# A change to a kernel

A Trainium2 kernel in Tile. Each change is traced through the code before it is run; then its result is given, and at the end why.

## The inputs

The reference program's inputs, by name, type and shape:

~~~text
x: float32 [8, 64, 256]
ctx_1024: float32 [8, 1024, 256]
L0_xattn_cos: float32 [1024, 32]
L0_xattn_sin: float32 [1024, 32]
L0_xattn_ln_lat_g: float32 [256]
L0_xattn_ln_lat_b: float32 [256]
L0_xattn_ln_ctx_g: float32 [256]
L0_xattn_ln_ctx_b: float32 [256]
L0_xattn_Wq: float32 [256, 1024]
L0_xattn_Wkv: float32 [256, 2048]
L0_xattn_Wo: float32 [1024, 256]
L0_xattn_bo: float32 [256]
L0_attn_Wqk: float32 [256, 512]
L0_attn_bqk: float32 [512]
L0_attn_Wgate: float32 [256, 16]
L0_attn_bgate: float32 [16]
L0_attn_Wproj: float32 [256, 256]
L0_attn_bproj: float32 [256]
L0_ffn_gate_w: float32 [256, 8]
L0_ffn_w1: float32 [8, 256, 512]
L0_ffn_b1: float32 [8, 512]
L0_ffn_ln1_g: float32 [8, 512]
L0_ffn_ln1_b: float32 [8, 512]
L0_ffn_w2: float32 [8, 512, 256]
L0_ffn_b2: float32 [8, 256]
L0_ffn_ln_g: float32 [256]
L0_ffn_ln_b: float32 [256]
L1_xattn_Wq: float32 [256, 256]
L1_xattn_bq: float32 [256]
L1_xattn_Wk: float32 [256, 256]
L1_xattn_bk: float32 [256]
L1_xattn_Wv: float32 [256, 256]
L1_xattn_bv: float32 [256]
L1_xattn_Wo: float32 [256, 256]
L1_xattn_bo: float32 [256]
L1_attn_lmlg: float32 [256]
L1_attn_theta: float32 [256]
L1_attn_last_conv_init: float32 [256]
L1_attn_ln_w: float32 [256]
L1_attn_ln_b: float32 [256]
L1_attn_w1: float32 [256, 1024]
L1_attn_b1: float32 [1024]
L1_attn_w2: float32 [1024, 256]
L1_attn_b2: float32 [256]
L1_ffn_W1: float32 [8, 256, 1024]
L1_ffn_b1: float32 [8, 1024]
L1_ffn_W2: float32 [8, 1024, 256]
L1_ffn_b2: float32 [8, 256]
L1_ffn_gate_W: float32 [256, 8]
L1_ffn_shared_W: float32 [256, 256]
L1_ffn_shared_b: float32 [256]
L1_ffn_gamma: float32 [256]
L1_ffn_beta: float32 [256]
~~~

## The kernel

This version passes the check below. Parts that the changes do not touch are left out, as marked.

~~~python
from contextlib import ExitStack
import numpy as np
import concourse.bass as bass
import concourse.tile as tile
from concourse import mybir
from concourse.masks import make_identity
F32 = mybir.dt.float32
FR = mybir.dt.float32r
H = mybir.dt.float16
I32 = mybir.dt.int32
U32 = mybir.dt.uint32
AF = mybir.ActivationFunctionType
ALU = mybir.AluOpType
AX = mybir.AxisListType
PS = bass.MemoryType.PSUM
B, N, D, S = 8, 64, 256, 1024
NT = 4
EPS = 1e-5
E11 = float(np.float32(np.exp(11.0)))
EM11 = float(np.float32(np.exp(-11.0)))
_PP = {}
_ncol = 0
# ... lines 23 to 28 left out
NPP = _ncol
_RR = {n: i for i, n in enumerate(("x0_bo", "a0_bkn", "a0_bp", "f0_g2", "f0_b2", "x1_bo", "a1_b2",
                                   "f1_sb", "f1_gam", "f1_bet"))}
NRR = len(_RR)
class K:
    def __init__(self, ctx, tc, a):
        self.ctx, self.tc, self.nc, self.a = ctx, tc, tc.nc, a
        self.uid = 0
        self.rrt = {}
        self.stop = None
    def pool(self, name, bufs, stack=None, space=None, side=None):
        kw = {} if space is None else {"space": space}
        if space is not bass.MemoryType.DRAM:
            kw["reuse_waits"] = "tile"
        return (stack or self.ctx).enter_context(self.tc.tile_pool(name=name, bufs=bufs, side=side, **kw))
    def t(self, pool, shape, dt, tag, bufs=None):
        self.uid += 1
        return pool.tile(shape, dt, tag=tag, name=f"{tag}_{self.uid}", bufs=bufs)
    def mm3(self, out, pairs, first=True, last=True):
        nc = self.nc
        n = len(pairs)
        for i, ((ah, al), (bh, bl)) in enumerate(pairs):
            nc.tensor.matmul(out, ah, bh, start=(first and i == 0), stop=False)
            nc.tensor.matmul(out, ah, bl, start=False, stop=False)
            nc.tensor.matmul(out, al, bh, start=False, stop=(last and i == n - 1))
    def rsqrt(self, pool, y, var, k):
        v = self.nc.vector
        w = self.t(pool, [128, 4, k], F32, f"rsq{k}")
        ve, vh, t = w[:, 0], w[:, 1], w[:, 2]
        v.tensor_scalar(ve, var, EPS, None, ALU.add)
        v.tensor_scalar(t.bitcast(I32), ve.bitcast(I32), 1, None, ALU.arith_shift_right)
        v.tensor_scalar(y.bitcast(I32), t.bitcast(I32), -1.0, float(0x5F3759DF), ALU.mult, ALU.add)
        v.tensor_scalar(vh, ve, -0.5, None, ALU.mult)
        for _ in range(3):
            v.tensor_tensor(t, y, y, ALU.mult)
            v.tensor_tensor(t, t, vh, ALU.mult)
            v.scalar_tensor_tensor(y, t, 1.5, y, ALU.add, ALU.mult)
    def ln(self, pool, out, x, dim=D):
        v = self.nc.vector
        st = self.t(pool, [128, 6], F32, "lnst")
        mv = self.t(pool, [128, 2], F32, "lnmv")
        r = self.t(pool, [128, 1], F32, "lnr")
        v.bn_stats(st, x)
        v.bn_aggr(mv, st)
        self.rsqrt(pool, r, mv[:, 1:2], 1)
        v.tensor_scalar(out, x, mv[:, 0:1], r, ALU.subtract, ALU.mult)
    def ln4(self, pool, outs, xs):
        v = self.nc.vector
        n = len(xs)
        st = self.t(pool, [128, n, 6], F32, "l4st")
        mv = self.t(pool, [128, n, 2], F32, "l4mv")
        r = self.t(pool, [128, n], F32, "l4r")
        for i in range(n):
            v.bn_stats(st[:, i], xs[i])
            v.bn_aggr(mv[:, i], st[:, i])
        self.rsqrt(pool, r, mv[:, :, 1], n)
        for i in range(n):
            v.tensor_scalar(outs[i], xs[i], mv[:, i, 0:1], r[:, i:i + 1], ALU.subtract, ALU.mult)
    def pp(self, name, i=0, w=1):
        o = _PP[name][0] + i
        return self.ppt[:, o:o + w]
    def load_rr(self, pool, *names, tag=None):
        for i, n in enumerate(names):
            self.rrt[n] = self.t(pool, [128, 256], F32, f"{tag}{i}" if tag else "rr_" + n)
            self.nc.scalar.dma_start(self.rrt[n], self.a["rr"][_RR[n]].partition_broadcast(128))
    def rr(self, name):
        return self.rrt[name]
    def run(self):
        nc, tc, a = self.nc, self.tc, self.a
        cp = self.cp = self.pool("const", 1)
        self.ident = cp.tile([128, 128], F32, name="ident")
        make_identity(nc, self.ident)
        self.identh = cp.tile([128, 128], H, name="identh")
        nc.vector.tensor_copy(self.identh, self.ident)
        self.ppt = cp.tile([128, NPP], F32, name="ppt")
# ... lines 104 to 107 left out
        for t in range(NT):
            nc.sync.dma_start(a["out"][t * 128:(t + 1) * 128, :], x[t])
    def tpose_split(self, psp, tag, nat, hi, lo, col, scale=None, bias=None, tmp=None, ftag="tps_f"):
        nc = self.nc
        ps = self.t(psp, [128, 2, 128], F32, tag)
# ... lines 113 to 124 left out
    def phase1(self):
        nc, tc, a = self.nc, self.tc, self.a
        v = nc.vector
        st = ExitStack()
        c1 = self.pool("p1c", 1, st)
        w1 = self.pool("p1w", 2, st)
        dr = self.pool("p1d", 1, st, bass.MemoryType.DRAM)
# ... lines 132 to 135 left out
        cosT = c1.tile([128, S], F32, name="cosT")
        sinT = c1.tile([128, S], F32, name="sinT")
        wkh = c1.tile([128, 4, 2, 256], FR, name="wkh")
        wkl = c1.tile([128, 4, 2, 256], FR, name="wkl")
        wvh = c1.tile([128, 2, 1024], H, name="wvh")
        wvl = c1.tile([128, 2, 1024], H, name="wvl")
        woh = c1.tile([128, 8, 256], H, name="woh")
        wol = c1.tile([128, 8, 256], H, name="wol")
        betak = c1.tile([128, 8], F32, name="betak")
        betav = c1.tile([128, 8], F32, name="betav")
        g32 = c1.tile([128, 2], F32, name="g32")
        XNh = [c1.tile([128, 258], FR, name=f"XNh{i}") for i in range(16)]
        XNl = [c1.tile([128, 256], FR, name=f"XNl{i}") for i in range(16)]
        qd = [dr.tile([B, 128, 2, 256], H, name=f"qd{g}") for g in range(4)]
        raws = {}
        def load_ctx(b):
            raw = self.t(c1, [128, 8, 256], F32, "raw")
            src = a["ctx"][b].rearrange("(c p) d -> p c d", p=128)
            for i in range(2):
                nc.sync.dma_start(raw[:, 4 * i:4 * i + 4], src[:, 4 * i:4 * i + 4])
            raws[b] = raw
        def load_w(src):
            r = self.t(w1, [128, 2, 256], F32, "sr")
            nc.scalar.dma_start(r, src)
            return r
        def load_wk(g):
            return load_w(a["x0_wk"][:, g * 256:(g + 1) * 256].rearrange("(k p) f -> p k f", p=128))
# ... lines 163 to 189 left out
        def prep_norm(b, c, mv, r):
            raw = raws[b]
            i = (b * 8 + c) % 16
            v.tensor_scalar(raw[:, c], raw[:, c], mv[:, c, 0:1], r[:, c:c + 1], ALU.subtract, ALU.mult)
        def prep_xn(b, c):
            raw = raws[b]
            i = (b * 8 + c) % 16
            nc.scalar.copy(XNh[i][:, 0:256], raw[:, c])
            nc.gpsimd.tensor_tensor(XNl[i], raw[:, c], XNh[i][:, 0:256].bitcast(F32), ALU.subtract)
        CTs = {}
        def prep_tp(b, hf, k):
            raw = raws[b]
            if k == 0:
                CTs[b, hf] = (self.t(w1, [128, 2, 512], FR, "cth", bufs=3), self.t(w1, [128, 2, 512], FR, "ctl", bufs=3))
            th, tl = CTs[b, hf]
            ps = self.t(pm, [128, 512], F32, "m")
            for c in range(4):
                nc.tensor.transpose(ps[:, c * 128:(c + 1) * 128], raw[:, hf * 4 + c, k * 128:(k + 1) * 128], self.ident)
            nc.scalar.copy(th[:, k], ps)
            v.tensor_tensor(tl[:, k], ps, th[:, k].bitcast(F32), ALU.subtract)
# ... lines 210 to 233 left out
        def kfin(u, hf):
            c0, t1 = kst.pop((u, hf))
            sl = slice(hf * 512, hf * 512 + 512)
            rs = self.t(w1, [128, 4, 512], H, "rs")
            nc.scalar.copy(rs[:, 0], c0)
            nc.scalar.copy(rs[:, 1], t1)
            nc.gpsimd.tensor_tensor(rs[:, 2], c0, rs[:, 0], ALU.subtract)
            nc.gpsimd.tensor_tensor(rs[:, 3], t1, rs[:, 1], ALU.subtract)
            for h in range(4):
                nc.sync.dma_start(KSs[u][:, h, sl], rs[h * 32:(h + 1) * 32])
        Qu = {}
        def load_q(u):
            b, g = units[u]
            Qu[u] = self.t(w1, [128, 2, 4, 64], H, "qu", bufs=3)
            nc.sync.dma_start(Qu[u].rearrange("p a h n -> p a (h n)"), qd[g][b])
        Ps = {}
        def qk(s):
            u, c2 = s // 4, s % 4
            KS, Q = KSs[u], Qu[u]
# ... lines 253 to 262 left out
        def psplit(s):
            e = Ps[s]
            ph = self.t(w1, [128, 2, 2, 128], FR, "ph", bufs=4)
            pl = self.t(w1, [128, 2, 2, 128], FR, "pl", bufs=4)
            nc.scalar.copy(ph, e)
            v.tensor_tensor(pl, e, ph.bitcast(F32), ALU.subtract)
            Ps[s] = (ph, pl)
        Os = {}
        def av(s):
            u, c2 = s // 4, s % 4
            b, g = units[u]
            if c2 == 0:
                Os[u] = [self.t(po, [128, 258], F32, f"o{pp}") for pp in range(2)]
            O = Os[u]
            ph, pl = Ps.pop(s)
            for cc in range(2):
                c = c2 * 2 + cc
                i = (b * 8 + c) % 16
                for pp in range(2):
                    nc.tensor.matmul(O[pp], ph[:, cc, pp], XNh[i], start=(c == 0), stop=False)
                    nc.tensor.matmul(O[pp][:, 0:256], ph[:, cc, pp], XNl[i], start=False, stop=False)
                    nc.tensor.matmul(O[pp], pl[:, cc, pp], XNh[i], start=False, stop=(c == 7))
        tails = {}
        def tail_a(u):
            O = Os.pop(u)
            on2 = self.t(w1, [128, 2, 256], F32, "on2")
            for pp in range(2):
                rd = self.t(w1, [128, 1], F32, "rd")
                v.reciprocal(rd, O[pp][:, 256:257])
                nc.scalar.activation(on2[:, pp], O[pp][:, 0:256], AF.Copy, scale=rd)
            tails[u] = on2
        def tail_b(u):
            on2 = tails[u]
            ps = self.t(pm, [128, 2, 2, 128], F32, "m")
            for pp in range(2):
                for k in range(2):
                    nc.tensor.transpose(ps[:, k, pp], on2[:, pp, k * 128:(k + 1) * 128], self.ident)
            oh = self.t(w1, [128, 2, 2, 128], H, "oh", bufs=1)
            ol = self.t(w1, [128, 2, 2, 128], H, "ol", bufs=1)
            nc.scalar.copy(oh, ps)
            v.tensor_tensor(ol, ps, oh, ALU.subtract)
            tails[u] = (oh, ol)
# ... lines 305 to 323 left out
        def beta(dst, j0, w):
            bp = self.t(pm, [128, 256], F32, "m")
            for k in range(2):
                nc.tensor.matmul(bp, brep[:, k], w[:, k], start=(k == 0), stop=(k == 1))
            d = self.t(w1, [128, 2, 128], F32, "e")
            v.tensor_tensor(d, bp.rearrange("p (a b) -> p a b", a=2), self.ident.unsqueeze(1).broadcast_to([128, 2, 128]), ALU.mult)
            v.tensor_reduce(dst[:, j0:j0 + 2], d, AX.X, ALU.add)
        def wk_split(g):
            w = wkr.pop(g)
            for k in range(2):
                nc.scalar.activation(wkh[:, g, k], w[:, k], AF.Copy, scale=self.pp("ctx_g", k))
                v.scalar_tensor_tensor(wkl[:, g, k], w[:, k], self.pp("ctx_g", k), wkh[:, g, k].bitcast(F32), ALU.mult, ALU.subtract)
            beta(betak, g * 2, w)
# ... lines 337 to 369 left out
        def queries(g):
            stg = self.t(w1, [128, B, 2, 4, 64], H, "KS", bufs=3)
            for h in range(4):
                wr = self.t(w1, [128, 2, 128], F32, "wqr")
                c0 = (g * 4 + h) * 128
                nc.sync.dma_start(wr, a["x0_wq"][:, c0:c0 + 128].rearrange("(k p) f -> p k f", p=128))
                wh = self.t(w1, [128, 2, 128], FR, "wqh")
                wl = self.t(w1, [128, 2, 128], FR, "wql")
                nc.scalar.copy(wh, wr)
                nc.gpsimd.tensor_tensor(wl, wr, wh.bitcast(F32), ALU.subtract)
                q = self.t(pk, [128, 8, 64], F32, "k")
                self.mm3(q, [((wh[:, k], wl[:, k]), (lth[:, k, :], ltl[:, k, :])) for k in range(2)])
                nc.scalar.copy(stg[:, :, 0, h], q)
                v.tensor_tensor(stg[:, :, 1, h], q, stg[:, :, 0, h], ALU.subtract)
            nc.sync.dma_start(qd[g].rearrange("b p a x -> p b (a x)"), stg.rearrange("p b a h n -> p b (a h n)"))
# ... lines 385 to 397 left out
        xb = []
# ... lines 399 to 403 left out
        def wv_split(q):
            wr = load_w(a["x0_wv"][:, q * 256:(q + 1) * 256].rearrange("(k p) f -> p k f", p=128))
            for k in range(2):
                o = slice(q * 256, q * 256 + 256)
                nc.scalar.activation(wvh[:, k, o], wr[:, k], AF.Copy, scale=g32[:, k:k + 1])
                v.scalar_tensor_tensor(wvl[:, k, o], wr[:, k], g32[:, k:k + 1], wvh[:, k, o], ALU.mult, ALU.subtract)
            beta(betav, q * 2, wr)
        def wo_split(q):
            wr = load_w(a["x0_wo"][q * 256:(q + 1) * 256, :].rearrange("(j p) f -> p j f", p=128))
            o = slice(q * 2, q * 2 + 2)
            nc.scalar.activation(woh[:, o], wr, AF.Copy, scale=64.0)
            v.scalar_tensor_tensor(wol[:, o], wr, 64.0, woh[:, o], ALU.mult, ALU.subtract)
# ... lines 416 to 419 left out
        NU = len(units)
# ... lines 421 to 480 left out
        return out
    def x0_out(self, pm, ot, woh, wol, xb, out):
        t = len(out)
        ps = self.t(pm, [128, 256], F32, "m")
        self.mm3(ps, [((ot[0][:, j], ot[1][:, j]), (woh[:, j], wol[:, j])) for j in range(8)])
        xt = self.t(self.xp, [128, 256], F32, f"x{t}")
        self.nc.vector.scalar_tensor_tensor(xt, ps, 1.0 / 64, xb[t], ALU.mult, ALU.add)
        out.append(xt)
# ... lines 489 to 549 left out
    def view(hl, off, a, b):
        return tuple(x[:, off:off + a * b].rearrange("p (a b) -> p a b", a=a) for x in hl)
    def small_split(self, pool, tag, shape, src, tmp=None, ttag=None):
        nc = self.nc
        raw = self.t(tmp or pool, shape, F32, ttag or tag + "r")
        nc.sync.dma_start(raw, src)
        hl = self.t(pool, [shape[0], 2] + list(shape[1:]), FR, tag)
        hi, lo = hl[:, 0], hl[:, 1]
        nc.scalar.copy(hi, raw)
        nc.gpsimd.tensor_tensor(lo, raw, hi.bitcast(F32), ALU.subtract)
        return hi, lo
    @staticmethod
    def drain(*gs):
        for g in gs:
            for _ in g:
                pass
    def phase2(self, x):
        nc, tc, a = self.nc, self.tc, self.a
        iota = self.cp.tile([128, 8], F32, name="iota8")
        nc.gpsimd.iota(iota, [[1, 8]], base=0, channel_multiplier=0, allow_small_or_imprecise_dtypes=True)
        self.iota8 = iota
        nstop = 9 if self.stop is None else int(self.stop)
        with ExitStack() as st:
            self.pA = self.pool("ps_A", 2, st, PS)
            self.ph = self.pool("ps_h", 2, st, PS)
            self.sm = self.pool("small", 2, st)
            self.R = self.pool("ring", 2, st)
            self.dr = self.pool("p2d", 1, st, bass.MemoryType.DRAM)
            skv = ExitStack()
            self.kvp = self.pool("kvp", 1, skv, side="right")
            self.kv_init()
            with ExitStack() as sa:
                self.pmm = self.pool("ps_mm", 2, sa, PS)
                if nstop >= 1:
                    with ExitStack() as s2:
                        x = self.attn0(x, s2)
                for b in range(self.KV0):
                    self.drain(self.kv(b))
                if nstop >= 2:
                    with ExitStack() as s2:
                        x = self.moe0(x, s2)
            if nstop >= 3:
                self.pmm = self.pool("ps_po", 1, st, PS)
                self.pops = self.pool("ps_ops", 1, st, PS)
                self.a1_init(st)
                x1 = Xattn1(self, st)
                xa, xb = [], []
                kvs = (p for b in range(self.KV0, B) for p in self.kv(b))
                for s, _ in enumerate(x1.run(x)):
                    for _ in range(self.KVR):
                        next(kvs, None)
                    if s == 0:
                        a1g = self.a1_half(x1.out, 0, (self.ph, "h"), (self.pops, "ops"), xa)
                    if nstop > 3 and len(x1.out) >= 2:
                        for _ in range(self.A1R):
                            next(a1g, None)
# ... lines 606 to 613 left out
                with tc.high_priority():
                    self.drain(self.a1_half(x1.out, 1, (self.pA, "A"), (self.pmm, "mm"), xb))
                    if nstop == 4:
                        return xa + xb
                for e in range(self.NB, self.NA):
                    self.drain(m1.job(e, (0,)))
                with tc.high_priority():
                    m1.pre(1, xb, self.pA, "A")
                for e in range(self.NA, 8):
                    self.drain(m1.job(e, (0, 1)))
                m1.post(0)
                for e in range(self.NA):
                    self.drain(m1.job(e, (1,)))
                m1.post(1)
                return [m1.out[t] for t in range(NT)]
            skv.close()
        return x
    KV0, KVR, NB, NA, A1R = 4, 2, 2, 4, 2
    def kv_init(self):
        a, c = self.a, self.kvp
        self.kvw = (self.small_split(c, "x1wk", [128, 2, 256], a["x1_wk"].rearrange("(k p) f -> p k f", p=128), c, "kk"),
                    self.small_split(c, "x1wv", [128, 2, 256], a["x1_wv"].rearrange("(k p) f -> p k f", p=128), c, "kk"))
        self.kd = [self.dr.tile([2, 3, 16, 8, S], H, name=f"kd{b}") for b in range(B)]
        self.vd = [self.dr.tile([2, 128, 8, 4 * 65], H, name=f"vd{b}") for b in range(B)]
    def kv(self, b):
        nc, a, w = self.nc, self.a, self.kvp
        wk, wv = self.kvw
        src = a["ctx"][b].rearrange("(c p) d -> p c d", p=128)
        for hf in range(2):
            raw = self.t(w, [128, 4, 256], F32, "raw", bufs=2)
            nc.sync.dma_start(raw, src[:, 4 * hf:4 * hf + 4])
            VS = self.t(w, [128, 4, 8, 65], H, "VS")
            nc.gpsimd.memset(VS[:, :, :, 32:33], 1.0)
            kk = self.t(w, [128, 2, 2, 512], H, "kk")
            th = self.t(w, [128, 2, 512], FR, "cth")
            tl = self.t(w, [128, 2, 512], FR, "ctl")
            for k in range(2):
                ps = self.t(self.ph, [128, 512], F32, "h")
                for cc in range(4):
                    nc.tensor.transpose(ps[:, cc * 128:(cc + 1) * 128], raw[:, cc, k * 128:(k + 1) * 128], self.ident)
                nc.scalar.copy(th[:, k], ps)
                nc.vector.tensor_tensor(tl[:, k], ps, th[:, k].bitcast(F32), ALU.subtract)
                yield
            for p in range(2):
                ps = self.t(self.ph, [128, 512], F32, "h")
                pc = slice(p * 128, p * 128 + 128)
                self.mm3(ps, [((wk[0][:, k, pc], wk[1][:, k, pc]), (th[:, k], tl[:, k])) for k in range(2)])
                nc.scalar.activation(kk[:, p, 0], ps, AF.Identity, bias=self.pp("x1_bk", p))
                nc.vector.scalar_tensor_tensor(kk[:, p, 1], ps, self.pp("x1_bk", p), kk[:, p, 0], ALU.add, ALU.subtract)
                yield
            for c2 in range(2):
                ps = self.t(self.ph, [128, 2, 256], F32, "h")
                for cc in range(2):
                    ss = slice((c2 * 2 + cc) * 128, (c2 * 2 + cc) * 128 + 128)
                    self.mm3(ps[:, cc], [((th[:, k, ss], tl[:, k, ss]), (wv[0][:, k], wv[1][:, k])) for k in range(2)])
                cb = slice(c2 * 2, c2 * 2 + 2)
                pv = ps.rearrange("p c (a b) -> p c a b", a=8)
                nc.scalar.copy(VS[:, cb, :, 0:32], pv)
                nc.vector.tensor_tensor(VS[:, cb, :, 33:65], pv, VS[:, cb, :, 0:32], ALU.subtract)
                yield
            sl = slice(hf * 512, hf * 512 + 512)
            for p in range(2):
                for j in range(3):
                    nc.sync.dma_start(self.kd[b][p, j][:, :, sl].rearrange("d q s -> q d s"), kk[:, p, j // 2])
            for q in range(2):
                nc.sync.dma_start(self.vd[b][q][:, 4 * hf:4 * hf + 4], VS[:, :, q * 4:q * 4 + 4].rearrange("p a b c -> p a (b c)"))
    def attn0(self, x, st):
        nc, a = self.nc, self.a
        w = self.pool("a0w", 2, st)
        c = self.pool("a0c", 1, st)
        W = lambda n: a[n].rearrange("(k p) f -> p k f", p=128)
        wq = self.view(self.wload(W("a0_wq")), 0, 2, 512)
        wk = self.view(self.wload(W("a0_wk")), 0, 2, 512)
        wnp = self.wload([W("a0_wn"), W("a0_wp")])
        wn, wp = self.view(wnp, 0, 2, 256), self.view(wnp, 512, 2, 256)
        self.load_rr(c, "a0_bkn", "a0_bp")
        wg = self.small_split(c, "a0wg", [128, 2, 16], W("a0_wg"))
        bg = c.tile([128, 16], F32, name="a0bg")
        nc.sync.dma_start(bg, a["a0_bg"].partition_broadcast(128))
        mask = c.tile([128, 16, 64], F32, name="a0mask")
        nc.sync.dma_start(mask, a["a0_mask"])
        par = c.tile([128, 256], F32, name="a0par")
        nc.sync.dma_start(par, a["a0_par"])
        zh = c.tile([128, 2, 512], FR, name="a0zh")
        zl = c.tile([128, 2, 512], FR, name="a0zl")
# ... lines 699 to 702 left out
        qs = c.tile([128, 4, 512], H, name="a0qs")
        kh = c.tile([128, 4, 512], H, name="a0kh")
        kl = c.tile([128, 4, 512], H, name="a0kl")
# ... lines 706 to 801 left out
    def moe0(self, x, st):
# ... lines 803 to 808 left out
        bt = c.tile([8, 256], F32, name="f0bt")
        nc.sync.dma_start(bt, a["f0_b2"])
        b1r = c.tile([16, 512], F32, name="f0b1r")
        nc.sync.dma_start(b1r, a["f0_b1"])
        selr = c.tile([16, 8, 128], F32, name="f0selr")
        nc.sync.dma_start(selr, a["f0_sel"])
        b1h = c.tile([16, 512], FR, name="f0b1h")
        b1s = c.tile([16, 512], FR, name="f0b1s")
        sel = c.tile([16, 8, 128], FR, name="f0sel")
# ... lines 818 to 820 left out
        zh = c.tile([128, 2, 512], FR, name="f0zh")
        zl = c.tile([128, 2, 512], FR, name="f0zl")
# ... lines 823 to 898 left out
    def filt(self, c):
        nc = self.nc
        v = nc.vector
        ga = self.t(c, [128, 2], F32, "fga")
        nc.scalar.activation(ga, self.pp("lmlg", 0, 2), AF.Exp)
        nc.scalar.activation(ga, ga, AF.Exp, scale=-1.0)
        cs = self.t(c, [128, 2, 2], F32, "fcs")
        kk = self.t(c, [128, 2, 2], F32, "fkk")
        MAGIC = 12582912.0
        v.tensor_scalar(cs[:, 0], self.pp("theta", 0, 2), float(np.pi / 2), None, ALU.add)
        v.tensor_copy(cs[:, 1], self.pp("theta", 0, 2))
        v.tensor_scalar(kk, cs, float(1 / (2 * np.pi)), MAGIC, ALU.mult, ALU.add)
        v.tensor_scalar(kk, kk, -MAGIC, None, ALU.add)
        c1 = float(np.float32(6.28125))
        c2 = float(2 * np.pi - 6.28125)
        v.scalar_tensor_tensor(cs, kk, -c1, cs, ALU.mult, ALU.add)
        v.scalar_tensor_tensor(cs, kk, -c2, cs, ALU.mult, ALU.add)
        v.tensor_scalar(cs, cs, 3.1415925, -3.1415925, ALU.min, ALU.max)
        nc.scalar.activation(cs, cs, AF.Sin)
        v.tensor_tensor(cs[:, 0], cs[:, 0], ga, ALU.mult)
        v.tensor_tensor(cs[:, 1], cs[:, 1], ga, ALU.mult)
        re = self.t(c, [128, 9, 2], F32, "fre")
        im = self.t(c, [128, 9, 2], F32, "fim")
        tt = self.t(c, [128, 2], F32, "ftt")
        v.memset(re[:, 0], 1.0)
        v.memset(im[:, 0], 0.0)
        for n in range(8):
            v.tensor_tensor(re[:, n + 1], re[:, n], cs[:, 0], ALU.mult)
            v.tensor_tensor(tt, im[:, n], cs[:, 1], ALU.mult)
            v.tensor_tensor(re[:, n + 1], re[:, n + 1], tt, ALU.subtract)
            v.tensor_tensor(im[:, n + 1], re[:, n], cs[:, 1], ALU.mult)
            v.tensor_tensor(tt, im[:, n], cs[:, 0], ALU.mult)
            v.tensor_tensor(im[:, n + 1], im[:, n + 1], tt, ALU.add)
        past = self.t(c, [128, 2, 8], F32, "fpa")
        for k in range(2):
            v.tensor_scalar(past[:, k], re[:, 1:9, k], self.pp("last", k), None, ALU.mult)
        return re, past
    def a1_init(self, st):
        nc, a = self.nc, self.a
        c = self.a1c = self.pool("a1c", 1, st)
        self.a1w = self.pool("a1w", 2, st)
        self.load_rr(c, "a1_b2")
        self.a1f = self.filt(c)
        self.hb1 = c.tile([128, 8], F32, name="hb1")
        nc.vector.tensor_scalar(self.hb1, self.pp("a1_b1", 0, 8), 0.5, None, ALU.mult)
        self.a1hT = c.tile([128, 2, 512], F32, name="a1hT")
    def a1_half(self, x, hf, tmp, acc, out):
        nc, a = self.nc, self.a
        v = nc.vector
        w, c = self.a1w, self.a1c
        pt, tt = tmp
        re, past = self.a1f
        hT = self.a1hT
        cv = self.t(w, [128, 2, 256], F32, "cv", bufs=1)
        T = (2 * hf, 2 * hf + 1)
# ... lines 954 to 956 left out
        st = self.t(w, [128, 2, 6], F32, "st")
# ... lines 958 to 1009 left out
        for fc in range(8):
# ... lines 1011 to 1024 left out
            for t in range(2):
                ts = slice(t * 128, t * 128 + 128)
                self.mm3(ops[:, t], [((gh[:, ts], gl[:, ts]), (w2[0][:, f4], w2[1][:, f4]))],
                         first=(fc == 0 and t == 0), last=(fc == 7 and t == 1))
            yield
        for i, t in enumerate(T):
            xb = self.t(w, [128, 256], F32, "xb")
            nc.gpsimd.tensor_tensor(xb, x[t], self.rr("a1_b2"), ALU.add)
            nc.gpsimd.tensor_tensor(xb, xb, x1s[i], ALU.add)
            xt = self.t(self.xp, [128, 256], F32, f"x{t}")
            v.tensor_tensor(xt, ops[:, i], xb, ALU.add)
            out.append(xt)
class Xattn1:
    LEAD = 10
    NK = 8
    HV, LV = (1, 5), (3, 7)
    def __init__(self, K, st):
        self.K = K
        nc, a = K.nc, K.a
        self.w = w = K.pool("x1w", 2, st)
        c = K.pool("x1c", 1, st)
        K.load_rr(c, "x1_bo")
        self.lns = c.tile([128, 1], F32, name="lns")
        nc.gpsimd.memset(self.lns, float(np.log(256.0)))
        self.KS = [c.tile([128, 2, S], H, name=f"x1KS{i}") for i in range(self.NK)]
        self.QB = [c.tile([128, 8, 2, 64], H, name=f"x1QB{i}") for i in range(3)]
        self.ML = c.tile([128, 8, 128], H, name="x1ML")
        nc.gpsimd.memset(self.ML, 0.0)
        for i in range(3):
            nc.gpsimd.memset(self.QB[i], 0.0)
        for i in range(self.NK):
            for p in range(2):
                nc.scalar.dma_start(self.KS[i][p * 64 + 48:p * 64 + 64].rearrange("p a b -> p (a b)"), a["x1_ext"][:, :2 * S])
        self.wo = K.small_split(c, "x1wo", [128, 2, 256], a["x1_wo"].rearrange("(k p) f -> p k f", p=128), w, "p")
        self.QS = [c.tile([128, 8, 256], H, name=f"x1QS{i}") for i in range(2)]
        self.VSs, self.nms, self.Ps, self.POs, self.ot = {}, {}, {}, {}, {}
        self.out = []
    def load(self, s):
        K = self.K
        b, pr = s // 8, s % 8
        T = self.KS[s // 2 % self.NK]
        for p in range(2):
            K.nc.sync.dma_start(T[p * 64:p * 64 + 48], K.kd[b][p][:, :, pr:pr + 2].rearrange("j d q s -> (j d) q s"))
    def loadv(self, q):
        K = self.K
        VS = self.VSs[q] = K.t(self.w, [128, 8, 4, 65], H, "VS")
        K.nc.sync.dma_start(VS.rearrange("p a b c -> p a (b c)"), K.vd[q // 2][q % 2])
    def ks(self, s):
        return self.KS[s // 2 % self.NK][:, s % 2]
    def queries(self, hf, x):
        K, w = self.K, self.w
        nc, a = K.nc, K.a
        v = nc.vector
        zh = K.t(w, [128, 2, 256], FR, "ph")
        zl = K.t(w, [128, 2, 256], FR, "pl")
        z2 = K.t(w, [128, 2, 256], F32, "p")
        wqs = [K.view(K.wload(a["x1_wq"][:, p4 * 512:(p4 + 1) * 512].rearrange("(k p) f -> p k f", p=128)), 0, 2, 512) for p4 in range(2)]
        K.ln4(w, [z2[:, 0], z2[:, 1]], [x[2 * hf], x[2 * hf + 1]])
        for t in range(2):
            K.tpose_split(K.pA, "A", z2[:, t], zh, zl, t * 128)
        yield
        QS = self.QS[hf]
        for p4 in range(2):
            wq = wqs[p4]
            for q2 in range(2):
                ps = K.t(K.pA, [128, 2, 512], F32, "A")
                for i in range(2):
                    q = q2 * 2 + i
                    pr = p4 * 4 + q
                    qc = slice(q * 128, q * 128 + 128)
                    K.mm3(ps[:, i, 0:256], [((wq[0][:, k, qc], wq[1][:, k, qc]), (zh[:, k], zl[:, k])) for k in range(2)])
                    f = K.t(w, [128, 256], F32, "qf", bufs=1)
                    nc.scalar.activation(f, ps[:, i, 0:256], AF.Identity, bias=K.pp("x1_bq", pr))
                    hh = K.t(w, [128, 256], H, "qh")
                    v.tensor_copy(hh, f)
                    v.scalar_tensor_tensor(QS[:, pr], hh, K.pp("m4"), f, ALU.mult, ALU.add)
                yield
    def qkmax(self, s):
        K, v = self.K, self.K.nc.vector
        b, pr = s // 8, s % 8
        QB = self.QB[b % 3]
        if pr == 0:
            for p in range(2):
                r = slice(p * 64, p * 64 + 64)
                v.tensor_copy(QB[r, :, p], self.QS[b // 4][r, :, (b % 4) * 64:(b % 4) * 64 + 64])
            self.nms[b] = K.t(self.w, [128, 8], F32, "nm")
        ps = K.t(K.pA, [128, 1024], F32, "A")
        for hf in range(2):
            hs = slice(hf * 512, (hf + 1) * 512)
            K.nc.tensor.matmul(ps[:, hs], QB[:, pr].rearrange("p a b -> p (a b)"), self.ks(s)[:, hs], start=True, stop=True)
        v.tensor_reduce(self.nms[b][:, pr:pr + 1], ps, AX.X, ALU.max, negate=True)
    def setmax(self, b):
        v = self.K.nc.vector
        ml, nm = self.ML, self.nms.pop(b)
        for p in range(2):
            r = slice(p * 64, p * 64 + 64)
            v.tensor_copy(ml[r, :, p * 64 + 48], nm[r])
            v.tensor_tensor(ml[r, :, p * 64 + 49], nm[r], ml[r, :, p * 64 + 48], ALU.subtract)
    def setmax2(self, b):
        K, v = self.K, self.K.nc.vector
        for h in range(2):
            mt = K.t(K.ph, [128, 4, 128], F32, "h")
            for pr in range(4):
                K.nc.tensor.matmul(mt[:, pr], self.ML[:, h * 4 + pr], K.identh, start=True, stop=True)
            for p in range(2):
                r = slice(p * 64 + 32, p * 64 + 64)
                q = self.QB[b % 3][r, h * 4:h * 4 + 4, p]
                v.tensor_tensor(q, mt[r, :, p * 64:(p + 1) * 64], q, ALU.add)
    def probs(self, s):
        K = self.K
        b, pr = s // 8, s % 8
        sc = K.t(K.pA, [128, 8, 128], F32, "A")
        for cc in range(8):
            K.nc.tensor.matmul(sc[:, cc], self.ks(s)[:, cc * 128:(cc + 1) * 128],
                               self.QB[b % 3][:, pr].rearrange("p a b -> p (a b)"), start=True, stop=True)
        P = K.t(self.w, [128, 8, 128], F32, "p")
        K.nc.scalar.activation(P, sc, AF.Exp, scale=0.25, bias=self.lns)
        self.Ps[s] = P
    def split(self, s):
        K, nc = self.K, self.K.nc
        pr, P = s % 8, self.Ps[s]
        ph = K.t(self.w, [128, 8, 128], H, "ph")
        pl = K.t(self.w, [128, 8, 128], H, "pl")
        if pr in self.HV:
            nc.vector.tensor_copy(ph, P)
        else:
            nc.scalar.copy(ph, P)
        (nc.vector if pr in self.LV else nc.gpsimd).tensor_tensor(pl, P, ph, ALU.subtract)
        self.Ps[s] = (ph, pl)
    def av(self, s):
        K, nc = self.K, self.K.nc
        b, pr = s // 8, s % 8
        if pr == 0:
            self.POs[b] = K.t(K.pmm, [128, 8, 33], F32, "mm")
        po = self.POs[b][:, pr]
        ph, pl = self.Ps.pop(s)
        VS = self.VSs[s // 4][:, :, s % 4]
        for cc in range(8):
            nc.tensor.matmul(po, ph[:, cc], VS[:, cc, 0:33], start=(cc == 0), stop=False)
            nc.tensor.matmul(po[:, 0:32], ph[:, cc], VS[:, cc, 33:65], start=False, stop=False)
            nc.tensor.matmul(po, pl[:, cc], VS[:, cc, 0:33], start=False, stop=(cc == 7))
    def project(self, b):
        K, v = self.K, self.K.nc.vector
        po = self.POs.pop(b)
        on = self.ot["on"] = K.t(self.w, [128, 8, 16], F32, "on")
        rd = K.t(self.w, [128, 8], F32, "rd")
        v.reciprocal(rd, po[:, :, 32])
        for p in range(2):
            r = slice(p * 64, p * 64 + 64)
            v.tensor_tensor(on[r], po[r, :, p * 16:(p + 1) * 16], rd[r].unsqueeze(2).broadcast_to([64, 8, 16]), ALU.mult)
    def project1(self, b):
        K, v, ot = self.K, self.K.nc.vector, self.ot
        on = ot["on"]
        if b % 2 == 0:
            ot[0] = (K.t(self.w, [128, 2, 128], FR, "oth"), K.t(self.w, [128, 2, 128], FR, "otl"))
        oth, otl = ot[0]
        ps = K.t(K.ph, [128, 2, 64], F32, "h")
        K.nc.tensor.transpose(ps.rearrange("p a b -> p (a b)"), on.rearrange("p a b -> p (a b)"), K.ident)
        h2 = slice((b % 2) * 64, (b % 2) * 64 + 64)
        of = K.t(self.w, [128, 2, 64], F32, "of", bufs=1)
        for p in range(2):
            v.tensor_scalar(of[:, p], ps[:, p], K.pp("x1_bv", p), None, ALU.add)
        v.tensor_copy(oth[:, :, h2], of)
        v.tensor_tensor(otl[:, :, h2], of, oth[:, :, h2].bitcast(F32), ALU.subtract)
        if b % 2 == 1:
            ot[1] = (b // 2, oth, otl)
    def project2(self, x):
        K, v = self.K, self.K.nc.vector
        t, oth, otl = self.ot.pop(1)
        pj = K.t(K.ph, [128, 256], F32, "h")
        K.mm3(pj, [((oth[:, k], otl[:, k]), (self.wo[0][:, k], self.wo[1][:, k])) for k in range(2)])
        xb = K.t(self.w, [128, 256], F32, "xb")
        K.nc.gpsimd.tensor_tensor(xb, x[t], K.rr("x1_bo"), ALU.add)
        xt = K.t(K.xp, [128, 256], F32, f"x{t}")
        v.tensor_tensor(xt, pj, xb, ALU.add)
        self.out.append(xt)
    def run(self, x):
        L = self.LEAD
        for s in range(0, L + 5, 2):
            self.load(s)
        yield from self.queries(0, x)
        q1 = self.queries(1, x)
        for s in range(-L, 64 + 6):
            n = s + L + 5
            if 0 <= s and n < 64 and n % 2 == 0:
                self.load(n)
            if -2 <= s < 62 and s % 4 == 2:
                self.loadv((s + 2) // 4)
            m = s + L
            if m < 64:
                self.qkmax(m)
                if m % 8 == 7:
                    self.setmax(m // 8)
            if 0 <= s + 1 < 64:
                self.probs(s + 1)
            if 0 <= s < 64:
                self.split(s)
            if m % 8 == 0 and 0 < m <= 64:
                self.setmax2(m // 8 - 1)
            if 0 <= s - 1 < 64:
                self.av(s - 1)
                if (s - 1) % 8 == 7:
                    self.project((s - 1) // 8)
            if s >= 10 and s % 8 == 2:
                self.project1((s - 10) // 8)
            if 1 in self.ot and s % 8 == 4:
                self.project2(x)
            if s >= 4:
                next(q1, None)
            yield
class Moe1:
    def __init__(self, K, st):
        self.K = K
        self.w = K.pool("f1w", 2, st, side="right")
        a, c = K.a, K.pool("f1c", 1, st, side="right")
        self.c = c
        K.load_rr(c, "f1_gam", "f1_bet", "f1_sb", tag="rr")
        self.gw = K.small_split(c, "f1gw", [128, 2, 8], a["f1_gw"].rearrange("(k p) f -> p k f", p=128))
        self.sw = K.small_split(c, "c4", [128, 2, 256], a["f1_sw"].rearrange("(k p) f -> p k f", p=128), self.w, "gf")
        self.bt = c.tile([8, 256], F32, name="f1bt")
        K.nc.sync.dma_start(self.bt, a["f1_b2"])
        self.zh, self.zl, self.comb, self.acc, self.xs, self.out = {}, {}, {}, {}, {}, {}
    def pre(self, hf, xs, pool, tag):
        K, w = self.K, self.w
# ... lines 1249 to 1251 left out
        T = (2 * hf, 2 * hf + 1)
# ... lines 1253 to 1263 left out
        ps = K.t(pool, [128, 2, 256], F32, tag)
# ... lines 1265 to 1276 left out
    def job(self, e, halves):
        K, w = self.K, self.w
        nc, v, a = K.nc, K.nc.vector, K.a
        OP = ((K.pops, "ops"), (K.pmm, "mm"))
        ops = {hf: K.t(OP[hf][0], [128, 2, 256], F32, OP[hf][1]) for hf in halves}
        n = 256 * len(halves)
        for hh in range(2):
# ... lines 1284 to 1303 left out
        for hf in halves:
# ... lines 1305 to 1307 left out
    def post(self, hf):
        K, w = self.K, self.w
        v = K.nc.vector
        T = (2 * hf, 2 * hf + 1)
        ys = [K.t(w, [128, 256], F32, "z", bufs=4) for _ in T]
        K.ln4(w, ys, [self.acc[t] for t in T])
# ... lines 1314 to 1320 left out
def _layout(i):
# ... lines 1322 to 1325 left out
    o["cosT"] = np.tile(f("L0_xattn_cos").T, (4, 1))
    o["sinT"] = np.tile(f("L0_xattn_sin").T, (4, 1))
# ... lines 1328 to 1340 left out
    bqk = f("L0_attn_bqk")
    ii, jj = np.arange(64)[:, None], np.arange(64)[None, :]
    win = np.array([max(4, 256 // 2 ** h) for h in range(16)])
    ok = (jj <= ii)[None] & (jj > ii - win[:, None, None])
    m = np.where(ok, 0.0, -1e30).astype(np.float32).transpose(1, 0, 2)[:, ho]
    o["a0_mask"] = np.concatenate([m, m], axis=0)
    par = np.zeros((2, 64, 8, 2, 16), np.float32)
    for h in range(2):
        par[h, :, :, h] = 1.0
    o["a0_par"] = par.reshape(128, 256)
    o["f0_gw"], o["f0_w1"], o["f0_b1"] = f("L0_ffn_gate_w"), f("L0_ffn_w1"), np.repeat(f("L0_ffn_b1"), 2, axis=0)
    o["f0_w2"], o["f0_b2"] = f("L0_ffn_w2"), f("L0_ffn_b2")
    o["f0_sel"] = np.repeat(np.repeat(np.eye(8, dtype=np.float32), 2, axis=0)[:, :, None], 128, axis=2)
    eo = lambda m: m.reshape(m.shape[:-1] + (8, 2, 16)).swapaxes(-3, -2).reshape(m.shape)
    o["x1_wk"] = eo(f("L1_xattn_Wk").T)
    o["x1_wv"] = f("L1_xattn_Wv").T
    o["x1_wo"] = np.ascontiguousarray(eo(f("L1_xattn_Wo")).T)
    def qst(m):
        m = m.reshape(m.shape[:-1] + (16, 16))
        return np.stack([m, m, m, np.zeros_like(m)], axis=-2).reshape(m.shape[:-2] + (1024,))
    o["x1_wq"] = qst(f("L1_xattn_Wq").T)
    ext = np.zeros((16, 8 * S), np.float16)
    ext[:2] = 1.0
    o["x1_ext"] = ext
    o["a1_w1"], o["a1_w2"] = f("L1_attn_w1"), f("L1_attn_w2")
    o["f1_gw"], o["f1_w1"], o["f1_w2"] = f("L1_ffn_gate_W"), f("L1_ffn_W1"), f("L1_ffn_W2")
    o["f1_sw"], o["f1_b2"] = f("L1_ffn_shared_W"), f("L1_ffn_b2")
    p = np.arange(128)
    cols = lambda v, n: v.reshape(n, 128).T
    pp = dict(
        lat_g=cols(f("L0_xattn_ln_lat_g"), 2), lat_b=cols(f("L0_xattn_ln_lat_b"), 2),
        ctx_g=cols(f("L0_xattn_ln_ctx_g"), 2), ctx_b=cols(f("L0_xattn_ln_ctx_b"), 2),
        a0_bq=cols(dup(bqk[:256]), 4), a0_bk=cols(dup(bqk[256:]), 4),
        f0_g=cols(f("L0_ffn_ln1_g").reshape(-1), 32), f0_b=cols(f("L0_ffn_ln1_b").reshape(-1), 32),
        x1_bq=cols(qst(f("L1_xattn_bq")), 8), x1_bk=cols(eo(f("L1_xattn_bk")), 2), x1_bv=cols(eo(f("L1_xattn_bv")), 2),
        lmlg=cols(f("L1_attn_lmlg"), 2), theta=cols(f("L1_attn_theta"), 2), last=cols(f("L1_attn_last_conv_init"), 2),
        ln_w=cols(f("L1_attn_ln_w"), 2), ln_b=cols(f("L1_attn_ln_b"), 2), a1_b1=cols(f("L1_attn_b1"), 8),
        f1_b1=cols(f("L1_ffn_b1").reshape(-1), 64),
        m32=-((p % 32) >= 16).astype(np.float32)[:, None], m4=-((p % 64) // 16 == 1).astype(np.float32)[:, None], odd=-(p % 2).astype(np.float32)[:, None])
    o["pp"] = np.concatenate([pp[n] for n in _PP], axis=1)
    rr = dict(x0_bo=f("L0_xattn_bo"), a0_bkn=hd(bqk[256:]), a0_bp=f("L0_attn_bproj"), f0_g2=f("L0_ffn_ln_g"),
              f0_b2=f("L0_ffn_ln_b"), x1_bo=f("L1_xattn_bo"), a1_b2=f("L1_attn_b2"), f1_sb=f("L1_ffn_shared_b"),
              f1_gam=f("L1_ffn_gamma"), f1_bet=f("L1_ffn_beta"))
    o["rr"] = np.stack([rr[n] for n in _RR])
    return {k: np.ascontiguousarray(v) for k, v in o.items()}
def kernel(**inputs):
    import concourse.bacc as _bacc
# ... lines 1388 to 1390 left out
    for n, arr in _layout(inputs).items():
        arrays[f"in_{n}"] = arr
        aps[n] = nc.dram_tensor(f"in_{n}", arr.shape, mybir.dt.from_np(arr.dtype), kind="ExternalInput").ap()
    aps["out"] = nc.dram_tensor("out_0", (512, 256), F32, kind="ExternalOutput").ap()
# ... lines 1395 to 1400 left out
~~~

## The check

Each version is built for the chip and then run in the instruction-level simulator with its race detector on. The run must end, and the outputs must be finite and agree with the reference within bounds. A version can fail by a data race, a semaphore race, a deadlock, NaN or inf, wrong values, a read of memory that it has not written, or a refusal by the build. The simulator fills memory that was never written with NaN and refuses most reads of bytes that still belong to an earlier tile. Tile gives a tile its slot at its first write; tiles of one tag take their slots in the order in which the code first writes them, while other ready work may be reordered; a deadlock over slots is found when the kernel is built. The race detector takes semaphore waits and drains, with what follows from them, as order. Queue order serves between TensorE's matmuls and transposes, except in the row-tile case below; on another engine it does not order a compute instruction's write after an earlier compute instruction's read, whatever the distance. It also counts as data races, when nothing orders them, two engines on one PSUM bank and 32-partition quadrant, reads included; two matmuls from different row tiles of one tiling mode into one bank and quadrant; and two Pool instructions in which different Q7 cores both read or both write the same 16 partitions, the cores being counted from each operand's start partition. A wait on an engine's compute instruction covers its earlier compute instructions. Most reads of SBUF or PSUM bytes last written under another tensor's name are refused, padding included.

## Change 1, to the kernel above

~~~diff
--- before.py
+++ after.py
@@ -575,14 +575,20 @@
             self.sm = self.pool("small", 2, st)
             self.R = self.pool("ring", 2, st)
             self.dr = self.pool("p2d", 1, st, bass.MemoryType.DRAM)
+            self.ec = self.pool("early", 1, st)
             skv = ExitStack()
             self.kvp = self.pool("kvp", 1, skv, side="right")
             self.kv_init()
+            self.load_rr(self.ec, "x1_bo", "a1_b2")
+            self.lns = self.ec.tile([128, 1], F32, name="lns")
+            nc.gpsimd.memset(self.lns, float(np.log(256.0)))
             with ExitStack() as sa:
                 self.pmm = self.pool("ps_mm", 2, sa, PS)
                 if nstop >= 1:
                     with ExitStack() as s2:
                         x = self.attn0(x, s2)
+                self.x1wo = self.small_split(self.ec, "x1wo", [128, 2, 256], a["x1_wo"].rearrange("(k p) f -> p k f", p=128), self.kvp, "kk")
+                self.a1f = self.filt(self.ec)
                 for b in range(self.KV0):
                     self.drain(self.kv(b))
                 if nstop >= 2:
@@ -630,10 +636,12 @@
         return x
     KV0, KVR, NB, NA, A1R = 4, 2, 2, 4, 2
     def kv_init(self):
-        a, c = self.a, self.kvp
+        nc, a, c = self.nc, self.a, self.kvp
         self.kvw = (self.small_split(c, "x1wk", [128, 2, 256], a["x1_wk"].rearrange("(k p) f -> p k f", p=128), c, "kk"),
                     self.small_split(c, "x1wv", [128, 2, 256], a["x1_wv"].rearrange("(k p) f -> p k f", p=128), c, "kk"))
-        self.kd = [self.dr.tile([2, 3, 16, 8, S], H, name=f"kd{b}") for b in range(B)]
+        self.kd = [self.dr.tile([128, 8, S], H, name=f"kd{b}") for b in range(B)]
+        for b in range(B):
+            nc.sync.dma_start(self.kd[b].rearrange("(p r) q s -> p r (q s)", p=2)[:, 48:64], a["x1_ext"])
         self.vd = [self.dr.tile([2, 128, 8, 4 * 65], H, name=f"vd{b}") for b in range(B)]
     def kv(self, b):
         nc, a, w = self.nc, self.a, self.kvp
@@ -674,7 +682,8 @@
             sl = slice(hf * 512, hf * 512 + 512)
             for p in range(2):
                 for j in range(3):
-                    nc.sync.dma_start(self.kd[b][p, j][:, :, sl].rearrange("d q s -> q d s"), kk[:, p, j // 2])
+                    r0 = p * 64 + j * 16
+                    nc.sync.dma_start(self.kd[b][r0:r0 + 16, :, sl].rearrange("d q s -> q d s"), kk[:, p, j // 2])
             for q in range(2):
                 nc.sync.dma_start(self.vd[b][q][:, 4 * hf:4 * hf + 4], VS[:, :, q * 4:q * 4 + 4].rearrange("p a b c -> p a (b c)"))
     def attn0(self, x, st):
@@ -937,8 +946,6 @@
         nc, a = self.nc, self.a
         c = self.a1c = self.pool("a1c", 1, st)
         self.a1w = self.pool("a1w", 2, st)
-        self.load_rr(c, "a1_b2")
-        self.a1f = self.filt(c)
         self.hb1 = c.tile([128, 8], F32, name="hb1")
         nc.vector.tensor_scalar(self.hb1, self.pp("a1_b1", 0, 8), 0.5, None, ALU.mult)
         self.a1hT = c.tile([128, 2, 512], F32, name="a1hT")
@@ -1043,19 +1050,12 @@
         nc, a = K.nc, K.a
         self.w = w = K.pool("x1w", 2, st)
         c = K.pool("x1c", 1, st)
-        K.load_rr(c, "x1_bo")
-        self.lns = c.tile([128, 1], F32, name="lns")
-        nc.gpsimd.memset(self.lns, float(np.log(256.0)))
         self.KS = [c.tile([128, 2, S], H, name=f"x1KS{i}") for i in range(self.NK)]
         self.QB = [c.tile([128, 8, 2, 64], H, name=f"x1QB{i}") for i in range(3)]
         self.ML = c.tile([128, 8, 128], H, name="x1ML")
         nc.gpsimd.memset(self.ML, 0.0)
         for i in range(3):
             nc.gpsimd.memset(self.QB[i], 0.0)
-        for i in range(self.NK):
-            for p in range(2):
-                nc.scalar.dma_start(self.KS[i][p * 64 + 48:p * 64 + 64].rearrange("p a b -> p (a b)"), a["x1_ext"][:, :2 * S])
-        self.wo = K.small_split(c, "x1wo", [128, 2, 256], a["x1_wo"].rearrange("(k p) f -> p k f", p=128), w, "p")
         self.QS = [c.tile([128, 8, 256], H, name=f"x1QS{i}") for i in range(2)]
         self.VSs, self.nms, self.Ps, self.POs, self.ot = {}, {}, {}, {}, {}
         self.out = []
@@ -1063,8 +1063,7 @@
         K = self.K
         b, pr = s // 8, s % 8
         T = self.KS[s // 2 % self.NK]
-        for p in range(2):
-            K.nc.sync.dma_start(T[p * 64:p * 64 + 48], K.kd[b][p][:, :, pr:pr + 2].rearrange("j d q s -> (j d) q s"))
+        K.nc.sync.dma_start(T, K.kd[b][:, pr:pr + 2])
     def loadv(self, q):
         K = self.K
         VS = self.VSs[q] = K.t(self.w, [128, 8, 4, 65], H, "VS")
@@ -1088,16 +1087,16 @@
             wq = wqs[p4]
             for q2 in range(2):
                 ps = K.t(K.pA, [128, 2, 512], F32, "A")
+                f = K.t(w, [128, 2, 256], F32, "p" if hf == 0 else "qf", bufs=2 - hf)
+                pr = p4 * 4 + q2 * 2
                 for i in range(2):
                     q = q2 * 2 + i
-                    pr = p4 * 4 + q
                     qc = slice(q * 128, q * 128 + 128)
                     K.mm3(ps[:, i, 0:256], [((wq[0][:, k, qc], wq[1][:, k, qc]), (zh[:, k], zl[:, k])) for k in range(2)])
-                    f = K.t(w, [128, 256], F32, "qf", bufs=1)
-                    nc.scalar.activation(f, ps[:, i, 0:256], AF.Identity, bias=K.pp("x1_bq", pr))
-                    hh = K.t(w, [128, 256], H, "qh")
-                    v.tensor_copy(hh, f)
-                    v.scalar_tensor_tensor(QS[:, pr], hh, K.pp("m4"), f, ALU.mult, ALU.add)
+                    nc.scalar.activation(f[:, i], ps[:, i, 0:256], AF.Identity, bias=K.pp("x1_bq", pr + i))
+                hh = K.t(w, [128, 2, 256], H, "qh", bufs=1)
+                v.tensor_copy(hh, f)
+                v.scalar_tensor_tensor(QS[:, pr:pr + 2], hh, K.pp("m4"), f, ALU.mult, ALU.add)
                 yield
     def qkmax(self, s):
         K, v = self.K, self.K.nc.vector
@@ -1138,7 +1137,7 @@
             K.nc.tensor.matmul(sc[:, cc], self.ks(s)[:, cc * 128:(cc + 1) * 128],
                                self.QB[b % 3][:, pr].rearrange("p a b -> p (a b)"), start=True, stop=True)
         P = K.t(self.w, [128, 8, 128], F32, "p")
-        K.nc.scalar.activation(P, sc, AF.Exp, scale=0.25, bias=self.lns)
+        K.nc.scalar.activation(P, sc, AF.Exp, scale=0.25, bias=K.lns)
         self.Ps[s] = P
     def split(self, s):
         K, nc = self.K, self.K.nc
@@ -1192,8 +1191,8 @@
         K, v = self.K, self.K.nc.vector
         t, oth, otl = self.ot.pop(1)
         pj = K.t(K.ph, [128, 256], F32, "h")
-        K.mm3(pj, [((oth[:, k], otl[:, k]), (self.wo[0][:, k], self.wo[1][:, k])) for k in range(2)])
-        xb = K.t(self.w, [128, 256], F32, "xb")
+        K.mm3(pj, [((oth[:, k], otl[:, k]), (K.x1wo[0][:, k], K.x1wo[1][:, k])) for k in range(2)])
+        xb = K.t(self.w, [128, 256], F32, "xb", bufs=1)
         K.nc.gpsimd.tensor_tensor(xb, x[t], K.rr("x1_bo"), ALU.add)
         xt = K.t(K.xp, [128, 256], F32, f"x{t}")
         v.tensor_tensor(xt, pj, xb, ALU.add)
@@ -1204,23 +1203,25 @@
             self.load(s)
         yield from self.queries(0, x)
         q1 = self.queries(1, x)
-        for s in range(-L, 64 + 6):
+        m, pend = 0, []
+        for s in range(-2, 64 + 6):
             n = s + L + 5
             if 0 <= s and n < 64 and n % 2 == 0:
                 self.load(n)
             if -2 <= s < 62 and s % 4 == 2:
                 self.loadv((s + 2) // 4)
-            m = s + L
-            if m < 64:
+            while m < min(64, 8 if s < -1 else s + L + 1, 10 + 3 * (s + 1) // 2):
                 self.qkmax(m)
-                if m % 8 == 7:
-                    self.setmax(m // 8)
+                m += 1
+                if m % 8 == 0:
+                    self.setmax(m // 8 - 1)
+                    pend.append((s + 1 if s >= 0 else s, m // 8 - 1))
             if 0 <= s + 1 < 64:
                 self.probs(s + 1)
             if 0 <= s < 64:
                 self.split(s)
-            if m % 8 == 0 and 0 < m <= 64:
-                self.setmax2(m // 8 - 1)
+            if pend and pend[0][0] <= s:
+                self.setmax2(pend.pop(0)[1])
             if 0 <= s - 1 < 64:
                 self.av(s - 1)
                 if (s - 1) % 8 == 7:
@@ -1359,8 +1360,8 @@
         m = m.reshape(m.shape[:-1] + (16, 16))
         return np.stack([m, m, m, np.zeros_like(m)], axis=-2).reshape(m.shape[:-2] + (1024,))
     o["x1_wq"] = qst(f("L1_xattn_Wq").T)
-    ext = np.zeros((16, 8 * S), np.float16)
-    ext[:2] = 1.0
+    ext = np.zeros((2, 16, 8 * S), np.float16)
+    ext[:, :2] = 1.0
     o["x1_ext"] = ext
     o["a1_w1"], o["a1_w2"] = f("L1_attn_w1"), f("L1_attn_w2")
     o["f1_gw"], o["f1_w1"], o["f1_w2"] = f("L1_ffn_gate_W"), f("L1_ffn_W1"), f("L1_ffn_W2")
~~~

### Trace

1. The diff, hunk by hunk.
- phase2: new pool `early` (bufs 1); `x1_bo`, `a1_b2`, `lns`, `x1wo` (staging tag "kk" of `kvp`) and `filt` move into it.
- kv_init: `kd[b]` becomes [128, 8, S]; DRAM-to-DRAM DMA of `x1_ext` into rows 48:64 of each half.
- kv: stores go to rows `r0:r0+16`.
- a1_init, Xattn1.__init__: the moved blocks and the per-KS ext loads are removed.
- load: one DMA fills all 128 partitions of `T`.
- queries: `f` is [128, 2, 256], tag "p" with bufs 2 (hf 0) or "qf" with bufs 1 (hf 1); `hh` has bufs 1.
- probs, project2: read `K.lns`, `K.x1wo`; `xb` has bufs 1.
- run: loop starts at s = -2; `qkmax` in a while loop; `setmax2` through `pend`.
- _layout: `ext` is [2, 16, 8192].

2. Are all rows of `kd` written before `load`? `r0` takes 0, 16, 32, 64, 80, 96; ext covers 48:64 and 112:128 over all 8·1024 columns. Together that is 128 rows. Destination [2, 16, 8192] matches `ext`. Old row `(j d)` of half p landed on partition p·64 + j·16 + d, which equals the new `r0 + d`. `ext[:, :2] = 1.0` puts ones on rows 48, 49, 112, 113, the rows that `setmax` addresses through columns `p * 64 + 48` and `+ 49`. Writers touch disjoint rows or columns of one tile, and Tile makes the reading DMA wait on them. Contents are unchanged.

3. Does `kv(b)` come before `load` of batch b in the code? `load(n)` for b = 4 has n = 32, at s = 17. phase2 takes 2 `next(kvs)` per yield. `kv` yields 6 times per half; the last stores of b = 4 are traced on call 13, of b = 7 on call 49. `queries(0)` yields 5 times, so body s follows 5 + (s + 2) yields. At s = 17: 24 yields, 48 calls. For b = 5 (s = 25): 64 calls against 25 needed. For b = 7 (s = 41) the generator is exhausted. Eight fewer yields leave ample margin. `loadv(8)` at s = 30 is later still.

4. The while loop by hand. `3 * (s + 1) // 2` groups as (3(s+1))//2.
- s = -2: min(64, 8, 8) = 8; qkmax 0..7, setmax(0), pend (-2, 0); setmax2(0) at s = -2.
- s = -1: min(10, 10); qkmax 8, 9; then probs(0), after setmax2(0).
- s = 0: 11. s = 1: min(12, 13) = 12. From here `s + L + 1` binds, so qkmax(s + 10) runs at s as before.
- s = 5: m reaches 16, setmax(1), pend (6, 1); setmax2(1) at s = 6; probs(8) at s = 7.
- s = 53: setmax(7); setmax2(7) at 54; probs(56) at 55.
Old code: setmax(b) at m = 8b + 7, setmax2(b) at m = 8b + 8, that is s = 8b − 3 and 8b − 2. Identical for b ≥ 1. `ML` is read by setmax2(0) at -2 and rewritten only at 5.

5. KS, QB and QS hazards. Initial loads 0..14 cover units 0..15, so qkmax 0..9 have data. `load(16)` at s = 1 overwrites KS[0], last read by probs(1) at s = 0; order is as before. QB[b % 3] is rewritten by qkmax(8b) at s = 8b − 10; the last probs of b − 3 runs at s = 8b − 18. `QS[1]` is first read by qkmax(32) at s = 22; `q1` advances at s = 4..8. All reads follow their writes.

6. Can tag "p" deadlock in queries(0)? Order: `z2`, f0..f3, then P tiles, two slots. `z2` is read only by `tpose_split`, traced before any `f`. Each `f` is read by `tensor_copy` and the `scalar_tensor_tensor` directly after. f1 waits on the release of `z2`, f2 on f0; neither depends on a later tile. The tag is sized by P (4096 B per partition); `f` needs 2048 B. `bufs=2 - hf` gives 2, equal to the pool's.

7. queries(1): `z2` on "p" is taken at s = 4 after P(5) and consumed in the same segment, unchanged. "qf" and "qh" with one slot are consumed within each segment. `ps` on "A" is [128, 2, 512] fp32, so i = 0 and 1 are separate banks; only ScalarE reads them. Indices: pr = 0, 2, 4, 6 with `pr + i` reproduce p4·4 + q. `hh`, `f`, `QS[:, pr:pr + 2]` are all [128, 2, 256], start at partition 0, and `m4` is a per-partition scalar. `f[:, 0]` and `f[:, 1]` are both written before the read.

8. Eight qkmax in a row on `pA` (2 slots of 2 banks): each tile is freed by its own `tensor_reduce`. The old loop did the same for s = -10..-3. `nm` has two slots: nms[0] is popped at s = -2, nms[1] taken at -1. `mt` shares "h" with `kv`, whose `ps` tiles are consumed before each yield. No slot is held across a wait for itself.

9. `x1wo` staging on "kk" (`kvp`, one slot). Order: x1wk raw, x1wv raw, x1wo raw, kv's `kk`. The raw tile is read by `nc.scalar.copy(hi, raw)` and the Pool subtract, whose output `hl` lies in `early` under its own tag. The slot frees without needing `kv`. Raw is 2048 B; `kk` is 4096 B. In `filt` every tag is allocated once; `re` and `past` stay live in `early` until their last readers in `a1_half`.

10. Moved names. `self.rrt["x1_bo"]`, `["a1_b2"]`, `K.lns`, `K.x1wo`, `self.a1f` are all set before their readers. Moe1's `load_rr(..., tag="rr")` uses other keys and another pool. `self.wo` and `self.lns` have no printed reader left. `early` opens before `kvp`, which is on the right side, and lives on `st`. The removed ext loads carried no wait that another access needed.

11. `xb` with one slot: project2 writes it on Pool and reads it on VectorE before the next call, 16 steps later.

12. Space. `early` holds 1024 + 1024 + 4096 B plus small tiles, about 6.4 KiB per partition, now live during attn0 and moe0. In `x1w`: "qf" 1024 → 2048 B, "qh" 2·512 → 1024 B, "xb" 2048 → 1024 B, net zero. The attn0 and moe0 totals depend on lines left out (wload, moe0, attn0), so the sum cannot be formed.

13. `a1g` is created at the first yield and advanced only once `len(x1.out) >= 2`; the steps remaining after project2 at s = 36 are unchanged. Lines 606 to 613 are left out.

14. Forecast. No fault is shown by the printed lines. The riskiest new access is the whole-tile `load` reading rows 48:64 and 112:128 of `kd`, closed by the ext DMA in `kv_init`. The remaining risk is a build refusal for the extra 6.4 KiB during moe0. The version is expected to pass.

Verdict before the run: it passes the check (chance of passing: 77 in 100).

### Result

The version passed the check.

## Why change 1 passed

A near version produced NaN or inf:

~~~text
NonfiniteError: the PE array's copy of I-14068's weights has 507 nonfinite elements, 3.094482421875%
~~~

From that version to this one:

~~~diff
--- before.py
+++ after.py
@@ -1211,5 +1211,5 @@
             if -2 <= s < 62 and s % 4 == 2:
                 self.loadv((s + 2) // 4)
-            while m < min(64, 8 if s < -1 else s + L, 10 + 3 * (s + 1) // 2):
+            while m < min(64, 8 if s < -1 else s + L + 1, 10 + 3 * (s + 1) // 2):
                 self.qkmax(m)
                 m += 1
~~~

The tightest place is the order of `setmax2(b)` and `probs(8b)`. The rule comes from the code: `setmax2` adds the negated maximum into rows 48, 49, 112 and 113 of `QB`, and `probs` must read `QB` after that, or `AF.Exp` sees unshifted scores.

The bound `s + L + 1` keeps this order. `m` reaches 16 at s = 5, `pend` gets (6, 1), `setmax2(1)` is traced at s = 6 and `probs(8)` at s = 7, with no step to spare.

With `s + L`, `m` reaches 16 at s = 6 and `pend` gets (7, 1). In the loop body `self.probs(s + 1)` stands above the `pend` test, so `probs(8)` reads `QB[1]` while those rows still hold the zeros copied from `QS`. The same holds for the first unit of batches 1 to 7. `P` is then 256·exp(0.25·score), which can exceed the float16 range of `ph`.

The message reports 507 nonfinite weights at 3.094482421875%, that is 507 of 16384, a 128×128 operand. It names no tile; I-14068 is likely the matmul in `av` with `ph[:, cc]` as weights. The original kernel was protected by `m % 8 == 0`, which also put `setmax2(1)` at s = 6. On a chip: not run.

The trace in hindsight. Step 4 decided it: it ran the while loop by hand and placed `setmax2(b)` at s = 8b − 2, one step before `probs(8b)`, as in the old loop. 

Step 14 ranked the whole-tile `load` as the riskiest access; the near version shows that the bound `s + L + 1` was tighter, and step 4 did not remark that it has no slack.

Steps 12 and 13 rested on left-out lines, and step 6 partly on `tpose_split`. The result settles the space doubt of steps 12 and 14: the build accepted `early` beside attn0 and moe0.

To carry over. When the loop bounds of a software pipeline are rewritten, list by hand the step, and the position inside the loop body, of each in-place update and of its first reader. Here an update traced after its reader showed up as overflow, not as a race.
